# A change to a kernel

A Trainium2 kernel in raw Bass. Each change is traced through the code before it is run; then its result is given, and at the end why.

## The inputs

From the reference program:

~~~python
kernel_name = 'mk_metaformer_d4_conv_nhwc768_r4_ae4983'
~~~

The reference program's inputs, by name, type and shape:

~~~text
x: float32 [4, 16, 16, 192]
L0_conv_qkv_w: float32 [144, 48]
L0_conv_proj_w: float32 [192, 192]
L0_conv_proj_b: float32 [192]
L0_ffn_Wg: float32 [3, 192]
L0_ffn_W1: float32 [3, 192, 768]
L0_ffn_b1: float32 [3, 768]
L0_ffn_W2: float32 [3, 768, 192]
L0_ffn_b2: float32 [3, 192]
L1_conv_w1: complex64 [4, 48, 48]
L1_conv_b1: complex64 [4, 48]
L1_conv_w2: complex64 [4, 48, 48]
L1_conv_b2: complex64 [4, 48]
L1_conv_Wb: float32 [192, 192]
L1_conv_bb: float32 [192]
L1_ffn_w_router: float32 [192, 8]
L1_ffn_wi: float32 [8, 192, 768]
L1_ffn_wo: float32 [8, 768, 192]
L2_conv_w_qkv: float32 [576, 192]
L2_conv_b_qkv: float32 [576]
L2_conv_lora_A: float32 [12, 192]
L2_conv_lora_B: float32 [576, 12]
L2_conv_w_proj: float32 [192, 192]
L2_conv_b_proj: float32 [192]
L2_conv_rel_pos_h: float32 [31, 16]
L2_conv_rel_pos_w: float32 [31, 16]
L2_ffn_Wg: float32 [192, 8]
L2_ffn_W1: float32 [8, 192, 768]
L2_ffn_b1: float32 [8, 768]
L2_ffn_W2: float32 [8, 768, 192]
L2_ffn_b2: float32 [8, 192]
L3_conv_qkv_w: float32 [192, 576]
L3_conv_qkv_b: float32 [576]
L3_conv_FacTu_w: float32 [192, 16]
L3_conv_q_facts_w: float32 [16, 16]
L3_conv_v_facts_w: float32 [16, 16]
L3_conv_FacTv_w: float32 [16, 192]
L3_conv_rel_pos_h: float32 [95, 16]
L3_conv_rel_pos_w: float32 [95, 16]
L3_conv_proj_w: float32 [192, 192]
L3_conv_proj_b: float32 [192]
L3_ffn_Wg: float32 [3, 192]
L3_ffn_W1: float32 [3, 192, 768]
L3_ffn_b1: float32 [3, 768]
L3_ffn_W2: float32 [3, 768, 192]
L3_ffn_b2: float32 [3, 192]
~~~

## The kernel

This version passes the check below. Parts that the changes do not touch are left out, as marked.

~~~python
import itertools
from contextlib import ExitStack
import numpy as np
import concourse.bass as bass
from concourse import mybir
F32 = mybir.dt.float32
F32R = mybir.dt.float32r
I32 = mybir.dt.int32
U32 = mybir.dt.uint32
ALU = mybir.AluOpType
ACT = mybir.ActivationFunctionType
AX_X = mybir.AxisListType.X
P = 128
D = 192
D2 = D - 128
HC = 96
IMGS = 4
SIDE = 16
IMG_TOK = SIDE * SIDE
TOK = IMGS * IMG_TOK
TILES = TOK // P
HEADS = 12
HD = 16
# ... lines 24 to 28 left out
HALF_HEADS = HEADS // 2
# ... lines 30 to 34 left out
CAPACITY = 40
E_TOP1, E_MOE = 3, 8
DMA = 16
START = 1
CHUNKS = 3
# ... lines 40 to 43 left out
SLOTS_CAPPED = CHUNKS * 112
SLOTS_MAX = CHUNKS * P
# ... lines 46 to 50 left out
PER_QUARTER = TILES // QUARTERS
class Chain:
    def __init__(self, eng, sem):
        self.eng, self.sem, self.count, self.base = eng, sem, 0, None
# ... lines 55 to 59 left out
        self.before, self.per, self.count, self.base = self.count, per, 0, i * per + self.count
# ... lines 61 to 63 left out
class Net:
    def __init__(self, nc, ctx, dram):
# ... lines 66 to 85 left out
        self.w2 = sb("w2", [P, 2, FCH, D])
        self.b1 = sb("b1", [P, 2, FCH])
        self.b2 = sb("b2", [P, 2, D])
        self.area = sb("area", [P, 2 * FCH * TOK])
        self.hidden = self.area[:, :].rearrange("p (b f t) -> p b f t", b=2, f=FCH)
        self.psum = ctx.enter_context(nc.psum_tensor("psum", [P, 8, 512], F32))
        self.rel = self.area[0:HC, 0:2 * SIDE * HC].rearrange("p (n a b) -> p n a b", n=2, a=SIDE)
# ... lines 93 to 101 left out
        self.rel_pick = sb("rel_pick", [2 * SIDE - 1, IMG_TOK])
        self.head_mask = sb("head_mask", [HC, 6])
        self.q_dram = nc.dram_tensor("q_scratch", [2, 2, 3, HC, IMGS, IMG_TOK], F32, kind="Internal").ap()
        self.k_dram = nc.dram_tensor("k_scratch", [2, 2, HC, IMGS, IMG_TOK], F32, kind="Internal").ap()
# ... lines 106 to 111 left out
        self.o_dram = nc.dram_tensor("o_scratch", [IMGS, HEADS, IMG_TOK, HD], F32, kind="Internal").ap()
    def sb(self, name, shape, dt=F32):
        return self.ctx.enter_context(self.nc.sbuf_tensor(name, shape, dt))
    def sem(self, name):
        self.sems.append(self.nc.alloc_semaphore(name))
        return self.sems[-1]
# ... lines 118 to 124 left out
        self.local = tag == "l0"
# ... lines 126 to 128 left out
        self.bq = net.sb(tag + "_bq", [HC, 2, 2])
# ... lines 130 to 132 left out
class Preparation:
    def __init__(self, net, l0, l2, l3, fourier):
        self.net, self.l2, self.l3 = net, l2, l3
# ... lines 136 to 158 left out
        half = TILES // 2
        x = d["x"].rearrange("(t p) c -> p t c", p=P)
        self.first = [(net.x_res[:, half * n:half * (n + 1), :], x[:, half * n:half * (n + 1), :]) for n in range(2)]
# ... lines 162 to 172 left out
        ps = self.net.psum
# ... lines 174 to 186 left out
    def low_rank_sums(self, dve):
        ps, done = self.net.psum, self.lowrank_ps
        dve.wait_ge(self.loaded, DMA * len(self.third))
        for k in range(2):
            for piece in range(2):
                dve.wait_ge(done, 2 * k + piece + 1)
                w = self.l2.w[:, k, 288 * piece:288 * (piece + 1)]
                dve.tensor_tensor(w, ps[0:HC, 1 + 2 * k + piece, 0:288], w, ALU.add).then_inc(self.added, 1)
# ... lines 195 to 197 left out
        for k in range(2):
            for n in range(2):
                dve.wait_ge(done, 8 + 2 * k)
                w = self.l3.w[:, k, 2 * D * n:2 * D * n + D]
                dve.tensor_tensor(w, ps[0:HC, 6 + k, D * n:D * (n + 1)], w, ALU.add).then_inc(self.added, 1)
def load_input(net, l0, prep):
    nc = net.nc
    first = DMA * len(prep.first)
# ... lines 206 to 228 left out
class Norm:
    BANKS = (0, 1), (4, 5), (3, 6), (0, 1)
    def __init__(self, net, n, gate=None, split=False):
        tag = f"ln{n}"
        self.net, self.which, self.gate, self.split = net, n % 2, gate, split
# ... lines 234 to 245 left out
        net = self.net
# ... lines 247 to 252 left out
        net = self.net
# ... lines 254 to 270 left out
        net = self.net
# ... lines 272 to 281 left out
        net = self.net
        for half in range(2):
# ... lines 284 to 287 left out
    def route(self, pe, q):
        net, gate = self.net, self.gate
        if q == 0:
            pe.wait_ge(gate.loaded, DMA * len(gate.loads))
# ... lines 292 to 301 left out
        net = self.net
# ... lines 303 to 305 left out
    def take_turned(self, act, q, banks):
        net = self.net
        for half in range(2):
            act.wait_ge(self.turned, 2 * q + half + 1)
            act.copy(net.x_chan[:, half, IMG_TOK * q:IMG_TOK * (q + 1)],
                     net.psum[0:HC, banks[half], 0:IMG_TOK]).then_inc(self.x_chan_ready, 1)
# ... lines 312 to 321 left out
        net, tiles = self.net, slice(2 * q, 2 * q + 2)
# ... lines 323 to 325 left out
        net, tiles = self.net, slice(2 * q, 2 * q + 2)
# ... lines 327 to 329 left out
def layer_norm(net, norm, first=None, start=()):
# ... lines 331 to 347 left out
def start_loads(net, queue, loads, loaded):
    with net.nc.allow_non_contiguous_dma(reason="a few bias rows"):
        for dst, src in loads:
            queue.dma_start(dst, src).then_inc(loaded, DMA)
# ... lines 352 to 354 left out
class Parts:
    def __init__(self, net):
        area, flat = net.area, "p b k f -> p (b k f)"
        w1, w2 = (w[0:HC].rearrange(flat) for w in (net.w1[:, :, :, :], net.w2[:, :, :, :]))
        spare = net.x_norm[0:HC].rearrange("p t c -> p (t c)")[:, 0:TOK]
        wide = "p (h t) -> p h t"
        def at(n):
            first = 2 * SIDE * HC + TOK * n
            return area[0:HC, first:first + 2 * TOK].rearrange(wide, h=2)
        last_of_rel = area[0:HC, 2 * SIDE * HC - TOK:2 * SIDE * HC]
        after = 2 * SIDE * HC + 8 * TOK
# ... lines 366 to 371 stand in the diff
        low = [at(4), *self.rel_values, self.keys]
        self.high = [[h.bitcast(F32R) for h in of] for of in high]
        self.low = [[of[:, n, :] for n in range(2)] for of in low]
        self.values = [[of[:, n, :] for n in range(2)] for of in (self.query, *self.rel_values, self.keys)]
KEY = 3
def attention(net, m, prep=None):
    nc, ps, tag = net.nc, net.psum, m.tag
# ... lines 379 to 386 stand in the diff
    const_loaded = sem(tag + "_const_loaded")
    v_set = sem(tag + "_v_set")
    looked, scored, mixed_ps, turned = (sem(f"{tag}_{n}") for n in ("looked", "scored", "mixed_psum", "turned"))
    max_ready, shift_ready = sem(tag + "_max_ready"), sem(tag + "_shift_ready")
    max_known = sem(tag + "_max_known") if m.local else max_ready
# ... lines 392 to 396 left out
    kinds = 1 if m.local else 3
    per_load = DMA * 6
    consts = DMA * (2 + (GROUPS if m.local else 0))
# ... lines 400 to 403 left out
    units = [(kind, half, 0, IMGS) for kind in range(kinds) for half in range(2)]
# ... lines 405 to 408 left out
    query, rel_h, rel_w = (v.rearrange("p h t -> p (h t)").rearrange("p (n a b) -> p n a b", a=SIDE, b=SIDE)
                           for v in (parts.query, *parts.rel_values))
    def store(eng, kind, half, part, first, last, done):
        dst = net.k_dram[part, half] if kind == KEY else net.q_dram[part, half, kind]
        src = (parts.high, parts.low)[part][kind][half]
        src = src.bitcast(F32) if part == 0 else src
        eng.dma_start(dst[:, first:last, :], src.rearrange("p (i t) -> p i t", i=IMGS)[:, first:last, :]).then_inc(done, DMA)
    def load_queries(eng, i, piece):
        half, (first, last) = piece // 2, PIECES[piece]
        for at, part, of in ((0, 0, kinds), (K0, 1, kinds), (QROWS, 0, 1)):
            src = net.q_dram[part, half, 0:of, :, i, :].rearrange("k (c n) t -> (k c) n t", n=HALF_HEADS)
            eng.dma_start(q_parts[at:at + HD * of, first:last, :].bitcast(F32),
                          src[:, first - HALF_HEADS * half:last - HALF_HEADS * half, :]).then_inc(loaded[piece], DMA)
    def load_keys(eng, i, piece):
        half, (first, last) = piece // 2, PIECES[piece]
        for at, part in ((0, 0), (K0, 0), (QROWS, 1)):
            src = net.k_dram[part, half, :, i, :].rearrange("(c n) t -> c n t", n=HALF_HEADS)
            eng.dma_start(k_parts[at:at + HD, first:last, :].bitcast(F32),
                          src[:, first - HALF_HEADS * half:last - HALF_HEADS * half, :]).then_inc(loaded[piece], DMA)
    def take_high(act, first, last):
        for kind, half, i, end in units[first:last]:
            at = slice(IMG_TOK * i, IMG_TOK * end)
            act.copy(parts.high[kind][half][:, at], parts.values[kind][half][:, at]).then_inc(high_sb, 1)
    def take_low(dve, first, last):
        for n in range(first, last):
            kind, half, i, end = units[n]
            at = slice(IMG_TOK * i, IMG_TOK * end)
            dve.wait_ge(high_sb, n + 1)
# ... lines 437 to 446 stand in the diff
                                net.x_chan[:, k, 512 * tc:512 * (tc + 1)], start=(k == 0), stop=(k == 1))
            ins.then_inc(qk_ps, 1)
        for b in range(4):
# ... lines 450 to 461 stand in the diff
        for b in range(4):
            if not m.local:
                pe.wait_ge(rel_h_sb, b + 1)
            channels(1, b % 2, b // 2, 4 + b)
        if m.local:
            pe.wait_ge(q_sb, 4)
# ... lines 468 to 477 left out
    def project_scalar(act):
        for b in range(4):
            half, tc = b // 2, b % 2
            act.wait_ge(qk_ps, b + 1)
            dst, src = parts.query[:, half, 512 * tc:512 * (tc + 1)], ps[0:HC, b, :]
            if m.local:
                dst = dst.rearrange("p (i c t) -> p i c t", i=2, c=2)
                src = src.rearrange("p (i t c) -> p i c t", i=2, c=2)
            act.activation(dst, src, ACT.Identity, bias=m.bq[:, 0, half:half + 1]).then_inc(q_sb, 1)
        act.wait_ge(q_sb, 4)
        take_high(act, 0, 2)
        if not m.local:
            for b in range(4):
                act.wait_ge(rel_ps, b + 1)
                act.copy(rel_h[:, :, REL * b:REL * (b + 1), :],
                         ps[0:HC, 4 + b, :].rearrange("p (a n b) -> p n a b", a=REL, b=SIDE)).then_inc(rel_h_sb, 1)
# ... lines 494 to 506 left out
    def project_vector(dve):
        def keys(b):
            half, tc = b % 2, b // 2
            dve.wait_ge(qk_ps, 4 + b + 1)
            dve.tensor_scalar(parts.keys[:, half, 512 * tc:512 * (tc + 1)], ps[0:HC, 4 + b, :],
                              m.bq[:, 1, half:half + 1], 0.25, ALU.add, ALU.mult).then_inc(k_sb, 1)
        def values(first):
            for b in (first, first + 1):
                dve.wait_ge(v_ps, b + 1)
                dve.tensor_tensor(net.v_tok[:, 2 * b:2 * b + 2, :],
# ... lines 517 to 529 stand in the diff
                dve.wait_ge(rel_ps, 4 + b + 1)
                dve.tensor_copy(rel_w[:, :, :, REL * b:REL * (b + 1)].rearrange("p n a b -> p (n a) b"),
                                ps[0:HC, b, :].rearrange("p (w n) -> p n w", w=REL)).then_inc(rel_w_sb, 1)
                if b < 2:
# ... lines 534 to 536 left out
        if not m.local:
# ... lines 538 to 569 left out
    with nc.Block() as block:
# ... lines 571 to 613 left out
        def _(pe):
            def query(h, c=None):
# ... lines 616 to 720 left out
        def _(dve):
# ... lines 722 to 741 left out
            def finish(i, g):
                dve.wait_ge(turned, i * GROUPS + (g + 1))
                heads = ps[:, 7, 0:IMG_TOK].rearrange("p (c n x) -> p c n x", c=2, n=GH)
                sums, inv = net.row_sum[:, group(g), :], net.inv_sum[:, group(g), :]
                src = heads[:, :, :, HD].rearrange("p c n -> p n c")
                if m.local:
# ... lines 748 to 751 left out
                    src = sums
# ... lines 753 to 779 left out
        def _(pool):
# ... lines 781 to 786 left out
            def store_heads(i, g):
                pool.wait_ge(mixed_sb, i * GROUPS + (g + 1))
                src = tiles_of(net.mixed, i).rearrange("p t c -> p (t c)")[
                    :, 2 * HD * GH * g:2 * HD * GH * (g + 1)].rearrange("p (n x) -> p n x", n=GH)
                dst = net.o_dram[bass.ds(i, 1), group(g), :, :].rearrange("i n (p t) c -> p (i n) (t c)", t=2)
                pool.dma_start(dst, src).then_inc(stored, DMA)
# ... lines 793 to 815 left out
            for a, b in ((HD, QROWS), (K0 + HD, P)):
                pool.dma_start(k_parts[a:b, :, :].bitcast(F32), net.onehot_dram[a:b, :].rearrange(
                    "r (u t) -> r u t", u=1).to_broadcast([b - a, HEADS, IMG_TOK])).then_inc(const_loaded, DMA)
            for g in range(GROUPS if m.local else 0):
                pool.dma_start(q_parts[HD:QROWS, group(g), :].bitcast(F32),
                               net.near_dram[:, g:g + 1, :].to_broadcast([2 * SIDE, GH, IMG_TOK])).then_inc(const_loaded, DMA)
# ... lines 822 to 837 left out
def attention_output(net, m, norm, start=()):
    nc, ps, tag = net.nc, net.psum, m.tag
# ... lines 840 to 844 left out
    with nc.Block() as block:
        @block.sync
        def _(sp):
            for loads, loaded in start:
                start_loads(net, sp, loads, loaded)
            if m.local:
                for q in range(2):
                    src = net.o_dram[2 * q:2 * q + 2].rearrange("i n t c -> (i n t c)").rearrange(
                        "(t p c) -> p t c", p=P, c=D)
                    sp.dma_start(net.mixed[:, 4 * q:4 * q + 4, :], src).then_inc(reread, DMA)
# ... lines 855 to 879 left out
        def _(dve):
            for b in range(4):
                dve.wait_ge(out_ps, b + 1)
                res = net.x_res[:, 2 * b:2 * b + 2, :]
                dve.tensor_tensor(res, ps[:, out_banks[b], 0:2 * D].rearrange("p (t c) -> p t c", t=2), res,
                                  ALU.add).then_inc(norm.res_ready, 1)
# ... lines 886 to 900 left out
        self.w2 = sb("fourier_w2", [HC, 2, 3, HC])
        self.b2 = sb("fourier_b2", [BHALF, 2, D])
# ... lines 903 to 920 left out
def fourier_mixer(net, f, before, norm, start=()):
    nc, ps = net.nc, net.psum
# ... lines 923 to 935 left out
    with nc.Block() as block:
# ... lines 937 to 1002 left out
        def _(dve):
            before.vector(dve)
            dve.tensor_scalar(f.w2[:, :, 0, :], f.w2[:, :, 2, :], -1.0, None, ALU.mult).then_inc(own, 1)
            for n in range(8):
                dve.wait_ge(spec_sb, n + 1)
                dve.tensor_scalar(f.spec_turn[:, n, 0, :], f.spec[:, n, 1, :], -1.0, None,
                                  ALU.mult).then_inc(spec_turned, 1)
# ... lines 1010 to 1020 left out
            for i in range(IMGS):
                dve.wait_ge(out_ps, i + 1)
                res = net.x_res[:, 2 * i:2 * i + 2, :]
                dve.tensor_tensor(res, ps[:, 2 * i, 0:2 * D].rearrange("p (t c) -> p t c", t=2), res,
                                  ALU.add).then_inc(norm.res_ready, 1)
# ... lines 1026 to 1031 left out
        def _(pool):
# ... lines 1033 to 1035 left out
            nc.gpsimd.dma_start(every, net.zeros[:, :, :].to_broadcast([P, E_MOE * SLOTS_MAX // P, ROW])).then_inc(slots_zeroed, DMA)
            nc.gpsimd.dma_start(net.sum_dram[TOK:, :].rearrange("(n p) f -> p n f", p=P),
                                net.zeros[:, :, 0:D].to_broadcast([P, SLOTS_MAX // P, D])).then_inc(slots_zeroed, DMA)
            pool.wait_ge(before.normed, PAIRS_OF_TILES)
            nc.gpsimd.tensor_tensor(net.x_res[:, :, :], net.x_res[:, :, :],
                                    f.bb[:, :, :].to_broadcast([P, TILES, D]), ALU.add).then_inc(bias_in, 1)
            pool.wait_ge(slots_zeroed, 2 * DMA)
def top1_feed_forward(net, tag, gate, prep=None, out=None):
    nc, ps, d = net.nc, net.psum, net.dram
    sb, sem = net.sb, net.sem
# ... lines 1046 to 1066 left out
    y_ps = sem(tag + "_y_psum")
# ... lines 1068 to 1070 left out
    with nc.Block() as block:
        @block.sync
        def _(sp):
# ... lines 1074 to 1079 left out
            def load_second(e, b):
                sp.dma_start(net.w2[:, b, :, :], w2_d[bass.ds(e, 1)].rearrange("e (k p) f -> p (e k) f", p=P)).then_inc(second_loaded[b], DMA)
                sp.dma_start(net.b2[:, b, :], b2_d[bass.ds(e, 1)].to_broadcast([P, D])).then_inc(second_loaded[b], DMA)
# ... lines 1083 to 1087 left out
            with sp.Fori(1, IMGS // 2) as j:
                for b in range(2):
                    sp.wait_ge(hidden_sb, START + j * (2 * FCH) + (b - 1) * FCH)
                    e = load_first(2 * j + b, b)
                    sp.wait_ge(y_added, START + 2 * j + (b - 1))
# ... lines 1093 to 1095 left out
            if out is not None:
                for i in (IMGS - 2, IMGS - 1):
                    sp.wait_ge(y_added, START + i + 1)
# ... lines 1099 to 1101 left out
        def _(pe):
# ... lines 1103 to 1109 left out
            pe.sem_inc(y_ps, START)
            pe.wait_ge(diff_ready, 1)
            def hidden_products(i, b):
                pe.wait_ge(first_loaded[b], (i - b) * DMA + 2 * DMA)
                if not isinstance(i, int) or i >= 1:
                    pe.wait_ge(hidden_sb, START + (i - 1) * FCH)
# ... lines 1116 to 1122 left out
            def output_products(i, b):
                pe.wait_ge(hidden_sb, START + i * FCH + FCH)
                pe.wait_ge(y_added, START + (i - b))
# ... lines 1126 to 1130 left out
                ins.then_inc(y_ps, 1)
# ... lines 1132 to 1140 left out
        def _(act):
            act.wait_ge(diff_ready, 1)
            act.activation(expd[:, :, :], logits[:, :, :], ACT.Exp).then_inc(exp_ready, 1)
            act.sem_inc(hidden_sb, START)
            with act.Fori(0, IMGS // 2) as j:
                for b in range(2):
                    act.wait_ge(first_loaded[b], j * (2 * DMA) + 2 * DMA)
                    act.wait_ge(y_ps, START + j * 2)
                    for fc in range(FCH):
                        act.wait_ge(hidden_ps, j * (2 * FCH) + (FCH * b + fc // 2 * 2 + 2))
                        act.activation(net.hidden[:, b, fc, 0:IMG_TOK],
                                       ps[:, 3 * b + fc // 2, IMG_TOK * (fc % 2):IMG_TOK * (fc % 2 + 1)],
                                       ACT.Gelu, bias=net.b1[:, b, fc:fc + 1]).then_inc(hidden_sb, 1)
        @block.vector
        def _(dve):
            dve.sem_inc(y_added, START)
# ... lines 1157 to 1159 left out
            each = [P, IMGS, E_TOP1]
# ... lines 1161 to 1164 left out
            dve.wait_ge(gate.loaded, DMA * len(gate.loads))
# ... lines 1166 to 1174 left out
            dve.tensor_tensor(logits[:, :, :], logits[:, :, :], most.to_broadcast(each), ALU.subtract).then_inc(diff_ready, 1)
# ... lines 1176 to 1181 left out
            dve.tensor_scalar(pick[:, :], first.rearrange("p i u -> p (i u)"), float(E_TOP1), None, ALU.add).then_inc(picked, 1)
            if prep:
                prep.low_rank_sums(dve)
            with dve.Fori(0, IMGS // 2) as j:
                chain.enter(j, 2)
                for b in range(2):
                    i = 2 * j + b
                    dve.wait_ge(y_ps, START + i + 1)
# ... lines 1190 to 1194 left out
                    dve.scalar_tensor_tensor(out=res, in0=y, scalar=small[:, 2, bass.ds(i, 1), 0], in1=res,
                                             op0=ALU.mult, op1=ALU.add).then_inc(y_added, 1)
                chain.leave(IMGS // 2)
class Gate:
    def __init__(self, net, tag, experts):
# ... lines 1200 to 1203 left out
        if experts == E_MOE:
            each = [P, TILES, E_MOE]
# ... lines 1206 to 1211 left out
            self.loads += [(net.upto[:, 0, :], d["upto"]), (self.token[:, :], d["token"]),
                           (self.slot_number[:, :], d[tag + "_slot_number"]), (self.spare[:, :, :], d[tag + "_spare"]),
                           (self.places[:, :, :], d["places"][0:spread].rearrange("(a u c) -> a u c", a=1, u=1).to_broadcast([P, 1, spread])),
                           (self.base[:, :, :], d[tag + "_base"].rearrange("(a t) e -> a t e", a=1).to_broadcast(each))]
class Experts:
    def __init__(self, net):
        free = net.area.shape[1]
        def cut(rows, n):
# ... lines 1220 to 1222 left out
            return net.area[0:rows, free:free + n]
        self.hidden = cut(P, FCH * SLOTS_MAX).rearrange("p (f s) -> p f s", f=FCH)
        self.y = cut(P, 2 * CHUNKS * D).rearrange("p (b c f) -> p b c f", b=2, c=CHUNKS)
        rest = free
        self.rows = cut(P, 2 * CHUNKS * ROW).rearrange("p (b c f) -> p b c f", b=2, c=CHUNKS)
        spare = net.k_parts[:, :, :].rearrange("p n t -> p (n t)")[:, 3 * SLOTS_MAX:]
        self.high = spare[:, 0:TILES * D].rearrange("p (t f) -> p t f", t=TILES)
        self.low = net.sb("tokens_low", [P, TILES, D], F32R)
        shift = net.shift.rearrange("p a b c t -> p (a b c t)")
        self.is_slot = [spare[:, TILES * D:TILES * D + SLOTS_MAX], *(shift[:, SLOTS_MAX * n:SLOTS_MAX * (n + 1)] for n in range(2))]
# ... lines 1233 to 1239 stand in the diff
    with_bias = capacity is None
    R = slots // CHUNKS
    used = slots if capacity is None else TILES * capacity
    w1_parts = net.q_parts[:, :, :].rearrange("p n t -> p (n t)").rearrange("p (a f) -> p a f", a=4)
    x_parts = net.k_parts[:, :, :].rearrange("p n t -> p (n t)")[:, 0:3 * used].rearrange("p (a s) -> p a s", a=3)
    base, spare, upto = gate.base, gate.spare, net.upto
    logits, expd, number, tmp, kept, before = (
        sb(f"{tag}_{n}", each) for n in ("logits", "expd", "number", "tmp", "kept", "before"))
# ... lines 1248 to 1254 left out
    trash = sb(tag + "_trash", [P, CHUNKS])
    left = sb(tag + "_left", [P, E_MOE, 1])
    filled = sb(tag + "_filled", [P, E_MOE, CHUNKS])
    row_weight, row_token = (sb(f"{tag}_{n}", [P, 2, CHUNKS]) for n in ("row_weight", "row_token"))
    row_index = sb(tag + "_row_index", [P, 2, CHUNKS], U32)
    every_weight = sb(tag + "_every_weight", [P, E_MOE, CHUNKS])
# ... lines 1261 to 1270 left out
    round_begun = sem(tag + "_round_begun")
# ... lines 1272 to 1284 left out
    y_ps = sem(tag + "_y_psum")
    y_sb = sem(tag + "_y_sbuf")
    y_added, added = sem(tag + "_y_added"), sem(tag + "_added")
    round_ended = sem(tag + "_round_ended")
    extra_ready = sem(tag + "_extra_ready")
    extra_ps = sem(tag + "_extra_psum")
# ... lines 1291 to 1296 stand in the diff
    ADDS = CHUNKS * DMA
    w1_d, w2_d = d[tag + "_w1"], d[tag + "_w2"]
    W1_LOADS, W2_LOADS = 3, 3 if with_bias else 1
    PAIRS = E_MOE // 2
    sorted_rows = net.sorted_dram[0:E_MOE * slots, :].rearrange("(e s) f -> e s f", e=E_MOE)
    chunked = "e (c p) f -> p (e c) f"
    def each_round(eng, body):
        if capacity is not None:
# ... lines 1305 to 1307 left out
        count = eng.value_load(rounds[0:1, 0:1], min_val=1, max_val=-(-TOK // slots))
        with eng.Fori(0, count) as r:
            body(r)
    def each_expert(eng, body, first=0, last=E_MOE):
# ... lines 1312 to 1314 left out
    def rows_of(e, k):
        size = (P, D2)[k]
        if capacity is None:
# ... lines 1318 to 1323 stand in the diff
        return r * PAIRS + (e // 2 if isinstance(e, int) else (e - b) // 2)
    with nc.Block() as block:
        @block.sync
        def _(sp):
            def load_w1(e, b):
                for first, size, at, k in ((0, P, 0, 0), (P, D2, 0, 1), (P, D2, D2, 1)):
                    sp.dma_start(net.w1[at:at + size, b, k, :], w1_d[bass.ds(e, 1), first:first + size, :].rearrange(
                        "e p f -> p (e f)")).then_inc(w1_loaded[b], DMA)
            def load_w2(e, b):
                sp.dma_start(net.w2[:, b, :, :], w2_d[bass.ds(e, 1)].rearrange("e (k p) f -> p (e k) f", p=P)).then_inc(w2_loaded[b], DMA)
                if with_bias:
                    sp.dma_start(net.b1[:, b, :], d[tag + "_b1"][bass.ds(e, 1)].rearrange("e p k -> p (e k)")).then_inc(w2_loaded[b], DMA)
                    sp.dma_start(net.b2[:, b, :], d[tag + "_b2"][bass.ds(e, 1)].to_broadcast([P, D])).then_inc(w2_loaded[b], DMA)
# ... lines 1337 to 1343 stand in the diff
                if capacity is None:
                    sp.wait_ge(dispatched, r * (2 * TILES * DMA) + 2 * TILES * DMA)
                    for e in range(2):
                        load_rows(e, e)
                with sp.Fori(1, PAIRS) as j:
                    for b in range(2):
                        e = 2 * j + b
                        sp.wait_ge(low_ready, START + job(r, e) - 1)
                        load_w1(e, b)
                        if capacity is None:
# ... lines 1354 to 1360 stand in the diff
            tiles = "(t p) f -> p t f"
            sp.dma_start(net.sum_dram[0:TOK, :].rearrange(tiles, p=P), net.x_res[:, :, :]).then_inc(sum_begun, DMA)
            each_round(sp, one_round)
            for q in range(QUARTERS):
                rows = slice(PER_QUARTER * P * q, PER_QUARTER * P * (q + 1))
                sp.dma_start(net.x_res[:, PER_QUARTER * q:PER_QUARTER * (q + 1), :],
                             net.sum_dram[rows, :].rearrange(tiles, p=P)).then_inc(reloaded[q], DMA)
        @block.tensor
        def _(pe):
# ... lines 1370 to 1372 left out
            if capacity is not None:
# ... lines 1374 to 1380 left out
            if capacity is not None:
# ... lines 1382 to 1399 left out
            pe.sem_inc(turned, START)
            pe.sem_inc(y_ps, START)
# ... lines 1402 to 1408 left out
            def pick_rows(r, e):
                for t in range(TILES):
                    pe.wait_ge(slots_marked, START + (r * PICKED_BY_PRODUCT + e) * TILES + (t + 1))
                    for k, size in enumerate((P, D2)):
                        for n, part in enumerate((x.high, x.low)):
                            ins = pe.matmul(ps[0:size, k, 0:used], part[:, t, P * k:P * k + size], x.is_slot[t % 3],
                                            start=(t == 0 and n == 0), stop=(t == TILES - 1 and n == 1))
                    ins.then_inc(slots_used if t < TILES - 1 else turned, 1)
            def expert(r, e, b, turn_next=True):
                n = job(r, e)
                pe.wait_ge(low_ready, START + n + 1)
                for fc in range(FCH):
                    pe.wait_ge(hidden_sb, HIDDEN_BANKS + n * FCH + fc - (HIDDEN_BANKS - 1))
                    out = ps[:, 2 + (2 * b + fc) % HIDDEN_BANKS, 0:used]
                    w = w1_parts[:, :, P * fc:P * (fc + 1)]
# ... lines 1424 to 1427 left out
                    ins = pe.matmul(out, w[:, 3, :], x_parts[:, 2, :], start=False, stop=True)
                    ins.then_inc(hidden_ps, 1)
                if turn_next and isinstance(e, int) and e + 1 < PICKED_BY_PRODUCT:
# ... lines 1431 to 1446 stand in the diff
                if turn_next:
                    pick_rows(r, 0)
                    for first in range(PICKED_BY_PRODUCT):
                        expert(r, first, first % 2)
                    first += 1
                each_expert(pe, lambda e, b: expert(r, e, b, turn_next), first, E_MOE - 2)
# ... lines 1453 to 1458 stand in the diff
            act.wait_ge(diff_ready, 1)
            act.activation(expd[:, :, :], logits[:, :, :], ACT.Exp).then_inc(exp_ready, 1)
            act.sem_inc(hidden_sb, HIDDEN_BANKS)
# ... lines 1462 to 1464 left out
            def high_rows(r, e):
                if capacity is None:
                    act.wait_ge(turned, START + job(r, e) + 1)
# ... lines 1468 to 1472 left out
            if capacity is not None:
                high_w1(0, 0, 0)
                for t in range(TILES):
                    act.wait_ge(spread_ps, 2 * t + 1)
                    act.copy(x.all[:, 0, :, t, :], ps[:, 2 * (t % 3), 0:E_MOE * CAPACITY].rearrange(
# ... lines 1478 to 1480 left out
            def expert(r, e, b):
# ... lines 1482 to 1484 left out
                for fc in range(FCH):
                    act.wait_ge(hidden_ps, n * FCH + (fc + 1))
                    act.activation(x.hidden[:, fc, 0:used], ps[:, 2 + (2 * b + fc) % HIDDEN_BANKS, 0:used], ACT.Relu,
                                   bias=net.b1[:, b, fc:fc + 1] if with_bias else 0.0).then_inc(hidden_sb, 1)
# ... lines 1489 to 1501 left out
        def _(dve):
            dve.sem_inc(low_ready, START)
            dve.sem_inc(y_sb, START)
            dve.sem_inc(row_known, START)
            dve.sem_inc(slots_marked, START)
            dve.sem_inc(added, BEFORE)
# ... lines 1508 to 1519 left out
            def low_w1(r, e, b):
                dve.wait_ge(high_ready, 2 * job(r, e) + 1)
                dve.tensor_tensor(w1_parts[:, 1:4:2, :], net.w1[:, b, :, :], w1_parts[:, 0:3:2, :], ALU.subtract)
            def low_rows(r, e):
                dve.wait_ge(high_ready, 2 * job(r, e) + 2)
# ... lines 1525 to 1531 left out
            dve.tensor_tensor(L, lps, most.to_broadcast(each), ALU.subtract).then_inc(diff_ready, 1)
# ... lines 1533 to 1538 left out
            dve.tensor_tensor(K, A, B, ALU.add).then_inc(hot_ready, 1)
# ... lines 1540 to 1548 left out
            dve.wait_ge(gate.loaded, DMA * len(gate.loads))
            dve.tensor_copy(net.x_norm[:, :, D], gate.token[:, :]).then_inc(extra_ready, 1)
# ... lines 1551 to 1554 left out
            if capacity is not None:
# ... lines 1556 to 1575 left out
                for first, last in ((0, CHUNKS - 1), (CHUNKS - 1, CHUNKS)):
                    size, n = sizes[first], last - first
# ... lines 1578 to 1585 left out
            if capacity is None:
                step(dve.tensor_copy(before[:, :, :], counts[1]))
                reach = 1
                src, dst = before, kept
                while reach < TILES:
                    dve.tensor_copy(dst[:, 0:reach, :], src[:, 0:reach, :])
                    step(dve.tensor_tensor(dst[:, reach:, :], src[:, reach:, :], src[:, 0:TILES - reach, :], ALU.add))
                    src, dst, reach = dst, src, 2 * reach
# ... lines 1594 to 1601 left out
                dve.sem_inc(counted, 1)
# ... lines 1603 to 1613 left out
            def mark_slots(r, e):
                dve.wait_ge(turned, START + job(r, e))
                for t in range(TILES):
                    if t >= 3:
                        dve.wait_ge(slots_used, (r * PICKED_BY_PRODUCT + e) * (TILES - 1) + (t - 2))
                    dve.tensor_scalar(x.is_slot[t % 3], gate.places[:, 0, :], kept[:, t, e:e + 1], None,
                                      ALU.is_equal).then_inc(slots_marked, 1)
            def know_rows(r, e, b):
                dve.wait_ge(added, BEFORE + job(r, e) - 1)
                one = slice(e, e + 1) if isinstance(e, int) else bass.ds(e, 1)
                if capacity is not None:
                    dve.tensor_copy(row_weight[:, b:b + 1, :], every_weight[:, one, :])
# ... lines 1626 to 1629 left out
                dve.tensor_copy(row_weight[:, b, :], x.rows[:, b, :, weight].rearrange("p c u -> p (c u)"))
                dve.tensor_tensor(row_token[:, b:b + 1, :], x.rows[:, b:b + 1, :, D], filled[:, one, :], ALU.mult).then_inc(row_masked, 1)
                dve.wait_ge(row_masked, job(r, e) + 1)
                dve.scalar_tensor_tensor(out=row_index[:, b, :], in0=row_token[:, b, :], scalar=float(ABSENT),
                                         in1=trash[:, :], op0=ALU.add, op1=ALU.min).then_inc(row_known, 1)
            def results(r, e, b):
                if with_bias:
# ... lines 1637 to 1655 stand in the diff
                    at, ok, row, w = place, keep[:, :, :], slot[:, :, :], now[:, :, :]
                    step(dve.tensor_scalar(ok, at, float(slots), None, ALU.is_le))
                    step(dve.scalar_tensor_tensor(out=ok, in0=at, scalar=0.0, in1=ok, op0=ALU.is_gt, op1=ALU.mult))
                    step(dve.tensor_tensor(row, at, first_slot, ALU.add))
                    step(dve.tensor_tensor(row, row, ok, ALU.mult))
                    step(dve.tensor_tensor(w, ok, spare[:, :, :], ALU.mult))
                    step(dve.tensor_tensor(w, spare[:, :, :], w, ALU.subtract))
                    dve.tensor_tensor(to_row[:, :, :], row, w, ALU.add).then_inc(rows_picked, 1)
                    dve.wait_ge(rows_picked, r + 1)
                    step(dve.tensor_scalar(at, at, float(slots), None, ALU.subtract))
                    number_of = gate.slot_number[:, :].rearrange("p (u c) -> p u c", u=1).to_broadcast([P, E_MOE, CHUNKS])
                    step(dve.tensor_tensor(filled[:, :, :], number_of, left[:, :, :].to_broadcast([P, E_MOE, CHUNKS]), ALU.is_lt))
                    step(dve.tensor_scalar(left[:, :, :], left[:, :, :], float(slots), None, ALU.subtract))
                    dve.wait_ge(slots_marked, START + r * (PICKED_BY_PRODUCT * TILES))
                    step(dve.tensor_scalar(K, K, float(slots), None, ALU.subtract))
# ... lines 1671 to 1675 left out
                if capacity is None:
# ... lines 1677 to 1681 left out
                each_expert(dve, next_and_this, 0, E_MOE - 2)
                next_and_this(E_MOE - 2, 0)
                know_rows(r, E_MOE - 1, 1)
                results(r, E_MOE - 1, 1)
# ... lines 1686 to 1699 stand in the diff
                pool.sem_inc(added, 1)
            def one_round(r):
                if capacity is None:
                    pool.wait_ge(rows_picked, r + 1)
                    pool.sem_inc(round_begun, 1)
# ... lines 1705 to 1711 left out
def metaformer(nc, dram, out):
    with ExitStack() as ctx:
        net = Net(nc, ctx, dram)
        l0, l2, l3 = (Mixer(net, t) for t in ("l0", "l2", "l3"))
# ... lines 1716 to 1720 left out
        prep = Preparation(net, l0, l2, l3, fourier)
        load_input(net, l0, prep)
        norm = Norm(net, 0)
        layer_norm(net, norm, first=(prep.second, prep.loaded_second), start=[(prep.second, prep.loaded_second)])
        attention(net, l0, prep)
        norm, gate = Norm(net, 1), Gate(net, "f0", E_TOP1)
        attention_output(net, l0, norm, [(gate.loads, gate.loaded)])
        top1_feed_forward(net, "f0", gate, prep)
        net.recycle_semaphores()
        gate = Gate(net, "f1", E_MOE)
# ... lines 1731 to 1744 stand in the diff
        attention_output(net, l3, norm, [(gate.loads, gate.loaded)])
        top1_feed_forward(net, "f3", gate, out=out)
        net.recycle_semaphores()
def constants():
    pos = np.arange(IMG_TOK)
    row, col = pos // SIDE, pos % SIDE
    s = np.arange(SIDE)
    onehot = np.concatenate([s[:, None] == row, s[:, None] == col]).astype(np.float32)
    onehot_rows = np.zeros((P, IMG_TOK), np.float32)
    for first in (HD, 64 + HD):
        onehot_rows[first:first + 2 * SIDE] = onehot
    near = np.empty((2 * SIDE, GROUPS, IMG_TOK), np.float32)
    pad = np.empty((GROUPS, IMG_TOK), np.float32)
    for g in range(GROUPS):
        dil = g + 1
        for n, at in enumerate((row, col)):
            gap = np.abs(s[:, None] - at)
            near[SIDE * n:SIDE * (n + 1), g] = np.where((gap == 0) | (gap == dil), 0.0, -BIG)
        rows, cols = ((1 + (a >= dil) + (a < SIDE - dil)) for a in (row, col))
        pad[g] = 9 - rows * cols
    near = near.reshape(2 * SIDE, GROUPS, P, 2).transpose(0, 1, 3, 2).reshape(2 * SIDE, GROUPS, IMG_TOK)
    pad_tok = np.ascontiguousarray(pad.reshape(GROUPS, P, 2).transpose(1, 0, 2))
    r = np.arange(2 * SIDE - 1)[:, None, None]
    rel_pick = (r == s[:, None] - s[None, :] + SIDE - 1).reshape(2 * SIDE - 1, IMG_TOK).astype(np.float32)
# ... lines 1769 to 1793 left out
def laid_out(inp):
# ... lines 1795 to 1821 left out
    b1, b2 = (a[f"L1_conv_b{n}"].view(np.float32).reshape(D, 2) for n in (1, 2))
# ... lines 1823 to 1844 left out
~~~

## The check

Each version is built for the chip and then run in the instruction-level simulator with its race detector on. The run must end, and the outputs must be finite and agree with the reference within bounds. A version can fail by a data race, a semaphore race, a deadlock, NaN or inf, wrong values, a read of memory that it has not written, or a refusal by the build. The simulator fills memory that was never written with NaN and refuses most reads of bytes that still belong to an earlier tile.

## Change 1, to the kernel above

~~~diff
--- before.py
+++ after.py
@@ -366,6 +366,7 @@
         self.query = at(0)
         self.rel_values = [at(6), w1[:, 0:2 * TOK].rearrange(wide, h=2)]
         self.keys = w2[:, 0:2 * TOK].rearrange(wide, h=2)
+        self.query_by_column = w2[:, 0:2 * TOK].rearrange("p (h b a) -> p h b a", h=2, b=SIDE)
         two, rel_w_high = at(2), at(0)
         k_high = [last_of_rel, w1[:, 2 * TOK:3 * TOK]]
         high = [[two[:, n, :] for n in range(2)], [area[0:HC, after:after + TOK], spare], [rel_w_high[:, n, :] for n in range(2)], k_high]
@@ -379,8 +380,8 @@
     sem = net.sem
     parts = Parts(net)
     qk_ps, q_sb, k_sb = (sem(f"{tag}_{n}") for n in ("qk_psum", "q_sbuf", "k_sbuf"))
+    q_by_column = sem(tag + "_q_by_column")
     v_ps, v_sb = sem(tag + "_v_psum"), sem(tag + "_v_sbuf")
-    table_ps, table_sb = sem(tag + "_table_psum"), sem(tag + "_table_sbuf")
     rel_ps, rel_h_sb, rel_w_sb = (sem(f"{tag}_{n}") for n in ("rel_psum", "rel_h_sbuf", "rel_w_sbuf"))
     high_sb, low_sb = sem(tag + "_high_sbuf"), sem(tag + "_low_sbuf")
     loaded = [sem(f"{tag}_heads_loaded{n}") for n in range(len(PIECES))]
@@ -437,10 +438,6 @@
             dve.tensor_tensor(parts.low[kind][half][:, at], parts.values[kind][half][:, at], parts.high[kind][half][:, at],
                               ALU.subtract).then_inc(low_sb, 1)
     def project_tensor(pe):
-        if not m.local:
-            for n in range(2):
-                pe.matmul(ps[0:HC, 6 + n, 0:IMG_TOK], m.rel_rows[:, n, :], net.rel_pick[:, :],
-                          start=True, stop=True).then_inc(table_ps, 1)
         def channels(j, half, tc, bank):
             for k in range(2):
                 ins = pe.matmul(ps[0:HC, bank, :], m.w[:, k, D * j + HC * half:D * j + HC * (half + 1)],
@@ -450,12 +447,13 @@
             channels(0, b // 2, b % 2, b)
         if not m.local:
             pe.wait_ge(q_sb, 4)
-            pe.wait_ge(table_sb, 2)
             for kind in range(2):
+                if kind == 1:
+                    pe.wait_ge(q_by_column, 4)
                 for b in range(4):
                     for n in range(REL):
                         pos = REL * b + n
-                        q = query[:, :, pos, :] if kind == 0 else query[:, :, :, pos]
+                        q = query[:, :, pos, :] if kind == 0 else parts.query_by_column[:, :, pos, :]
                         ins = pe.matmul(ps[0:HC, 4 * (1 - kind) + b, P * n:P * (n + 1)], net.rel[:, kind, pos, :], q,
                                         start=True, stop=True)
                     ins.then_inc(rel_ps, 1)
@@ -517,13 +515,13 @@
                                   ps[:, 2 + b, 0:2 * D].rearrange("p (t c) -> p t c", t=2),
                                   m.bv[:, :, :].to_broadcast([P, 2, D]), ALU.add).then_inc(v_sb, 1)
         if not m.local:
-            for n in range(2):
-                dve.wait_ge(table_ps, n + 1)
-                each = [HC, IMG_TOK, HALF_HEADS]
-                dve.tensor_tensor(net.rel[:, n, :, :].rearrange("p a (b j) -> p (a b) j", j=HALF_HEADS),
-                                  ps[0:HC, 6 + n, 0:IMG_TOK].rearrange("p (m u) -> p m u", u=1).to_broadcast(each),
-                                  net.head_mask[:, :].rearrange("p (u j) -> p u j", u=1).to_broadcast(each),
-                                  ALU.mult).then_inc(table_sb, 1)
+            rows = 512 // SIDE
+            for b in range(4):
+                half, tc = b // 2, b % 2
+                dve.wait_ge(qk_ps, b + 1)
+                dve.tensor_scalar(parts.query_by_column[:, half, :, rows * tc:rows * (tc + 1)],
+                                  ps[0:HC, b, :].rearrange("p (a b) -> p b a", b=SIDE), m.bq[:, 0, half:half + 1], None,
+                                  ALU.add).then_inc(q_by_column, 1)
         take_low(dve, 0, 2)
         if not m.local:
             for b in range(4):
@@ -1233,7 +1231,18 @@
         free = rest
         self.all = cut(P, 2 * E_MOE * TILES * CAPACITY).rearrange("p (k e t c) -> p k e t c", k=2, e=E_MOE, t=TILES)
         self.spread = cut(P, 2 * E_MOE * CAPACITY).rearrange("p (b e c) -> p b e c", b=2, e=E_MOE)
-def moe_feed_forward(net, tag, slots, capacity, gate, norm):
+def table_products(net, m, pe, table_ps):
+    for n in range(2):
+        ins = pe.matmul(net.psum[0:HC, 2, IMG_TOK * n:IMG_TOK * (n + 1)], m.rel_rows[:, n, :], net.rel_pick[:, :], start=True, stop=True)
+    ins.then_inc(table_ps, 1)
+def table_of_heads(net, dve, table_ps):
+    dve.wait_ge(table_ps, 1)
+    for n in range(2):
+        each = [HC, IMG_TOK, HALF_HEADS]
+        dve.tensor_tensor(net.rel[:, n, :, :].rearrange("p a (b j) -> p (a b) j", j=HALF_HEADS),
+                          net.psum[0:HC, 2, IMG_TOK * n:IMG_TOK * (n + 1)].rearrange("p (m u) -> p m u", u=1).to_broadcast(each),
+                          net.head_mask[:, :].rearrange("p (u j) -> p u j", u=1).to_broadcast(each), ALU.mult)
+def moe_feed_forward(net, tag, slots, capacity, gate, norm, following):
     nc, ps, d = net.nc, net.psum, net.dram
     sb, sem, x = net.sb, net.sem, net.experts
     each = [P, TILES, E_MOE]
@@ -1291,6 +1300,7 @@
     row_masked, row_known = sem(tag + "_row_masked"), sem(tag + "_row_known")
     bias_added = sem(tag + "_bias_added")
     sum_begun = sem(tag + "_sum_begun")
+    table_ps = sem(tag + "_table_psum")
     slots_marked, slots_used = sem(tag + "_slots_marked"), sem(tag + "_slots_used")
     reloaded = [sem(f"{tag}_reloaded{q}") for q in range(QUARTERS)]
     sizes = [R] * (CHUNKS - 1) + [used - R * (CHUNKS - 1)]
@@ -1318,6 +1328,8 @@
             return ps[0:size, k, 0:used]
         every = x.all[0:size, k, e:e + 1, :, :] if isinstance(e, int) else x.all[0:size, k, bass.ds(e, 1), :, :]
         return every.rearrange("p e t c -> p (e t c)")
+    def products_of(c, size):
+        return ps[0:size, 6 + c % 2, D * (c // 2):D * (c // 2 + 1)]
     def job(r, e):
         return r * E_MOE + e
     def pair(r, e, b):
@@ -1337,7 +1349,7 @@
             def load_rows(e, b):
                 sp.dma_start(x.rows[0:R, b, :, :], sorted_rows[bass.ds(e, 1)].rearrange(chunked, c=CHUNKS)).then_inc(rows_loaded[b], DMA)
             def one_round(r):
-                sp.wait_ge(y_sb, START + 2 * job(r, 0))
+                sp.wait_ge(y_sb, START + CHUNKS * job(r, 0))
                 for e in range(2):
                     load_w1(e, e)
                     load_w2(e, e)
@@ -1354,7 +1366,7 @@
                             sp.wait_ge(turned, START + job(r, e) - 1)
                             sp.wait_ge(row_known, START + job(r, e) - 1)
                             load_rows(e, b)
-                        sp.wait_ge(y_sb, START + 2 * job(r, e) - 2)
+                        sp.wait_ge(y_sb, START + CHUNKS * job(r, e) - CHUNKS)
                         load_w2(e, b)
                 sp.wait_ge(added, BEFORE + r * E_MOE + E_MOE)
                 sp.sem_inc(round_ended, 1)
@@ -1431,16 +1443,17 @@
                     pick_rows(r, e + 1)
                 elif turn_next:
                     turn_rows(r, e + 1, 1 - b)
-                pe.wait_ge(y_sb, START + 2 * n)
+                pe.wait_ge(y_sb, START + CHUNKS * n)
                 pe.wait_ge(w2_loaded[b], pair(r, e, b) * (W2_LOADS * DMA) + W2_LOADS * DMA)
                 for c in range(CHUNKS):
+                    if c == 2:
+                        pe.wait_ge(y_sb, START + CHUNKS * n + 1)
                     for fc in range(FCH):
                         if c == 0:
                             pe.wait_ge(hidden_sb, HIDDEN_BANKS + n * FCH + (fc + 1))
-                        ins = pe.matmul(ps[0:R, 6 + c // 2, D * (c % 2):D * (c % 2 + 1)], x.hidden[:, fc, R * c:R * (c + 1)],
+                        ins = pe.matmul(products_of(c, R), x.hidden[:, fc, R * c:R * (c + 1)],
                                         net.w2[:, b, fc, :], start=(fc == 0), stop=(fc == FCH - 1))
-                    if c > 0:
-                        ins.then_inc(y_ps, 1)
+                    ins.then_inc(y_ps, 1)
             def one_round(r):
                 turn_next = capacity is None
                 first = 0
@@ -1453,6 +1466,7 @@
                 expert(r, E_MOE - 2, 0, turn_next)
                 expert(r, E_MOE - 1, 1, turn_next=False)
             each_round(pe, one_round)
+            table_products(net, following, pe, table_ps)
             norm.tensor(pe)
         @block.scalar
         def _(act):
@@ -1637,19 +1651,14 @@
                     dve.wait_ge(w2_loaded[b], pair(r, e, b) * (W2_LOADS * DMA) + W2_LOADS * DMA)
                 dve.wait_ge(row_known, START + job(r, e) + 1)
                 dve.wait_ge(added, BEFORE + job(r, e) - 1)
-                for bank, chunks in ((6, 2), (7, CHUNKS - 2)):
-                    first = 2 * (bank - 6)
-                    dve.wait_ge(y_ps, START + 2 * job(r, e) + (bank - 5))
-                    y = x.y[0:R, b, first:first + chunks, :]
-                    sums = ps[0:R, bank, 0:chunks * D].rearrange("p (c f) -> p c f", c=chunks)
+                for c, size in enumerate(sizes):
+                    dve.wait_ge(y_ps, START + CHUNKS * job(r, e) + (c + 1))
+                    y, src = x.y[0:size, b, c, :], products_of(c, size)
                     if with_bias:
-                        dve.tensor_tensor(y, sums, net.b2[0:R, b:b + 1, :].to_broadcast([R, chunks, D]), ALU.add).then_inc(bias_added, 1)
-                        dve.wait_ge(bias_added, 2 * job(r, e) + (bank - 5))
-                    for c in range(first, first + chunks):
-                        size = sizes[c]
-                        src = x.y[0:size, b, c, :] if with_bias else sums[0:size, c - first, :]
-                        ins = dve.tensor_scalar(x.y[0:size, b, c, :], src, row_weight[0:size, b, c:c + 1], None, ALU.mult)
-                    ins.then_inc(y_sb, 1)
+                        dve.tensor_tensor(y, src, net.b2[0:size, b, :], ALU.add).then_inc(bias_added, 1)
+                        dve.wait_ge(bias_added, CHUNKS * job(r, e) + (c + 1))
+                        src = y
+                    dve.tensor_scalar(y, src, row_weight[0:size, b, c:c + 1], None, ALU.mult).then_inc(y_sb, 1)
             def one_round(r):
                 if capacity is None:
                     chain.enter(r, ROUND_STEPS)
@@ -1686,14 +1695,14 @@
                 if capacity is None:
                     assert chain.count == ROUND_STEPS
             each_round(dve, one_round)
+            table_of_heads(net, dve, table_ps)
             norm.vector(dve, reloaded)
         @block.gpsimd
         def _(pool):
             def add_rows(r, e, b):
                 for c, size in enumerate(sizes):
-                    if c != 1:
-                        pool.wait_ge(y_sb, START + 2 * job(r, e) + (2 if c else 1))
-                        pool.sem_inc(round_begun, 1)
+                    pool.wait_ge(y_sb, START + CHUNKS * job(r, e) + (c + 1))
+                    pool.sem_inc(round_begun, 1)
                     pool.indirect_dma_start(net.sum_dram[:, :], bass.IndirectOffsetOnAxis(ap=row_index[0:size, b, c:c + 1], axis=0),
                                             x.y[0:size, b, c, :], None, compute_op=ALU.add).then_inc(y_added, DMA)
                 pool.wait_ge(y_added, job(r, e) * ADDS + ADDS)
@@ -1731,14 +1740,14 @@
         norm = Norm(net, 3, gate)
         fourier_mixer(net, fourier, Norm(net, 2), norm, [(gate.loads, gate.loaded)])
         norm = Norm(net, 4)
-        moe_feed_forward(net, "f1", SLOTS_CAPPED, CAPACITY, gate, norm)
+        moe_feed_forward(net, "f1", SLOTS_CAPPED, CAPACITY, gate, norm, l2)
         net.recycle_semaphores()
         attention(net, l2)
         gate = Gate(net, "f2", E_MOE)
         norm = Norm(net, 5, gate, split=True)
         attention_output(net, l2, norm, [(gate.loads, gate.loaded)])
         norm = Norm(net, 6)
-        moe_feed_forward(net, "f2", SLOTS_MAX, None, gate, norm)
+        moe_feed_forward(net, "f2", SLOTS_MAX, None, gate, norm, l3)
         net.recycle_semaphores()
         attention(net, l3)
         norm, gate = Norm(net, 7), Gate(net, "f3", E_TOP1)
~~~

### Trace

1. Hunks in order.
- `Parts`: new view `query_by_column` [HC, 2, 16, 64] over the same `w2` bytes as `keys`.
- `attention`: semaphore `q_by_column` added, `table_ps` and `table_sb` removed.
- `project_tensor`: table matmuls into banks 6 and 7 removed, with `pe.wait_ge(table_sb, 2)`. Kind 1 waits `q_by_column` 4 and reads `query_by_column`.
- `project_vector`: table multiply removed. Four `tensor_scalar` now read `ps[0:HC, b, :]`, b = 0..3, and write `query_by_column`.
- New `table_products` (PE, bank 2) and `table_of_heads` (DVE, writes `net.rel`).
- `moe_feed_forward`: new `table_ps`, `products_of` (bank `6 + c % 2`), and `y_ps`, `y_sb`, `bias_added` counted 3 per job instead of 2 on SP, PE, DVE and Pool.
- Table functions called after `each_round`; `l2` and `l3` passed as `following`.

2. Run order. `attention(net, l0, prep)` is local, so the `not m.local` hunks are inactive there. The first changed code met is `moe_feed_forward` "f1", then `attention(net, l2)`.

3. Layout of `products_of`. c=0 is bank 6, columns 0:192. c=1 is bank 7, columns 0:192. c=2 is bank 6, columns 192:384. Can PE write c=2 while DVE reads c=0 in bank 6? PE waits `y_sb >= START + 3n + 1`, raised by the `tensor_scalar` that ends c=0. With bias, the PSUM read is the earlier `tensor_tensor`, which `bias_added` orders before it. That wait closes the question. DVE reads c=1 in bank 7 while PE writes bank 6, and these are different banks. The `start=True` of c=2 clears written-bits of bank 6, but the c=0 group is finished and read by then.

4. Counts per job n, START = 1. `y_ps` rises 3 per job. DVE waits 1+3n+(c+1): n=0 gives 2, 3, 4; n=3 gives 11, 12, 13; n=7 gives 23, 24, 25 = 1+24. PE waits `y_sb >= 1+3n` before c=0, so all three reads of job n-1 are done before banks 6 and 7 are rewritten. `bias_added` waits 3n+c+1 give 1, 2, 3 for n=0, one increment each. No cycle arises: DVE c=0 needs only PE c=0 and waits that the old code also held (`row_known`, `added`, `w2_loaded`).

5. SP. `load_w2(e, b)` overwrites the slot of job n-2. The wait `1 + 3n - 3` = 1+3(n-1) means jobs 0..n-2 finished on DVE: e=2 waits 4, e=7 waits 19. That covers both PE's `w2` reads and DVE's `b2` reads. The round-start wait 1+3·8r is 25 for r=1, the full previous round.

6. Pool. It waits 1+3n+(c+1) before each scatter of chunk c, matching DVE's increment. `round_begun` now rises 3 per job instead of 2. The lines that might wait on it are left out, so nothing is concluded from it.

7. `table_products` writes bank 2, rows 0:96, columns 0:512, after the last expert. Hidden products use bank `2 + (2b + fc) % HIDDEN_BANKS`, so bank 2 is among them, and ACT reads it. For the last expert PE waited `hidden_sb >= HIDDEN_BANKS + n*FCH + (fc+1)` for every fc at c=0, so all of ACT's Relu reads had completed. PE's own writes stay in order, since the Trainium skill, "PSUM — Partial Sum Buffer", states that matmuls start and complete in program order. The second `start=True` clears bits only, so columns 0:256 keep their data, and one increment on the last matmul covers both. `norm.tensor` follows on PE; `BANKS` lists (0,1), (4,5), (3,6), with no bank 2, but its body is left out.

8. `table_of_heads` writes `net.rel` = `area[0:96, 0:3072]`. `net.hidden` views the whole `area` as 2·FCH·1024 columns. `Experts` cuts `x.hidden`, `x.y`, `x.rows`, `x.all` starting from `free = area.shape[1]`, and the body of `cut` is partly left out, so an overlap with columns 0:3072 cannot be formed here. The two writes cover `rel[:, 0]` and `rel[:, 1]`, disjoint, and read PSUM after `table_ps >= 1`. They carry no increment; the reader is PE in a later `nc.Block`, and the block's closing behaviour is not printed. The loads of `m.rel_rows`, `rel_pick` and `head_mask` are left out as well.

9. `query_by_column` and `keys` share bytes. DVE writes the former for b = 0..3; PE reads it in kind 1 after `q_by_column >= 4`. `keys(b)` waits `qk_ps >= 4 + b + 1`, raised by `channels(1, ...)`, which PE issues after all kind-1 matmuls. In-order completion closes this overwrite. Shapes agree: destination [96, 16, 32], source `(a b) -> b a` of 512 gives [96, 16, 32]. The moving operand `[:, :, pos, :]` is 2×64 = 128 columns, ordered (half, image, row) as `query[:, :, :, pos]` was.

10. PE's kind-1 writes go to bank `4*(1-1) + b` = 0..3. They follow `q_sb >= 4` (ACT's reads) and `q_by_column >= 4` (DVE's reads), so the write side is ordered.

11. The two readers of banks 0..3. ACT: `act.wait_ge(qk_ps, b + 1)`, then `act.activation(dst, src, ...)` with `src = ps[0:HC, b, :]`. DVE, new: `dve.wait_ge(qk_ps, b + 1)`, then `tensor_scalar` from `ps[0:HC, b, :]`. Is either ordered after the other? For b=0 both are released when `qk_ps` reaches 1, and both read bank 0, partitions 0..95, three quadrants, all 512 columns. The same holds at 2, 3, 4 for banks 1, 2, 3. The DVE loop holds no wait on `q_sb`, and ACT's loop holds no wait on `q_by_column`. The new loop stands directly under `if not m.local:` after the definition of `values`, so no earlier DVE wait in `project_vector` is printed that reaches ACT's progress. The Trainium skill, "PSUM — Partial Sum Buffer", states that two engines on one bank and quadrant at once raise a collision error, a ScalarE read against a VectorE read included, and that colliding readers mostly get wrong data. This is raw Bass, so nothing adds the wait. Before the change, DVE read these banks only after `rel_ps >= 5`, which followed `q_sb >= 4`. The pair of reads is unordered on every schedule.

12. Weighing. Steps 3 to 5, 7, 9 and 10 close on printed waits. Steps 6 and 8 rest partly on lines left out and show no fault in what is printed. Step 11 shows ACT and DVE reading banks 0..3 with only the shared `qk_ps` wait, first in `attention(net, l2)`. The forecast is failure by a PSUM bank conflict, counted as a data race.

Verdict before the run: it fails with a data race (chance of passing: 22 in 100).

### Result

The version failed with a data race.

~~~text
PsumBankConflict: PSUM bank conflict (core 0): Activation READ(psum) and the earlier DVE READ(psum) both use PSUM bank 0, partitions 0-31, and nothing orders them: the earlier instruction is DVE instruction #479 and engine Activation is only synchronized with DVE instructions through #478.
Prior Instruction I-4472 : DVE TensorScalarPtr wait:S[l2_qk_psum]>=1 out=[dt.float32@w2_set:[[2304, 96], [64, 16], [1, 32]]] in=[dt.float32@psum_set:[[4096, 96], [1, 16], [16, 32]], dt.float32@l2_bq_set:[[4, 96], [1, 1]]] op0=AluOpType.add reverse0=False op1=AluOpType.bypass reverse1=False apply_transpose=False is_tensor_scalar_addr=False is_scalar_tensor_tensor=False is_tensor_tensor_scan=False negate_second_output=False  update:S[l2_q_by_column]++1
Current Instruction I-4283 : ACT Activation wait:S[l2_qk_psum]>=1 out=[dt.float32@area_set+3072:[[12288, 96], [1, 512]]] in=[dt.float32@psum_set:[[4096, 96], [1, 512]], dt.float32@l2_bq_set:[[4, 96], [1, 1]], 1, 0] func=ActivationFunctionType.Identity  update:S[l2_q_sbuf]++1
~~~

## Trying a fix

Step 11 found this: DVE `TensorScalarPtr` I-4472 and ACT `Activation` I-4283 both wait only for `l2_qk_psum` >= 1 and read bank 0. DVE must wait for `q_sb`, which ACT raises after reading bank b; the one loop line covers all four banks.

~~~diff
--- before.py
+++ after.py
@@ -519,5 +519,5 @@
             for b in range(4):
                 half, tc = b // 2, b % 2
-                dve.wait_ge(qk_ps, b + 1)
+                dve.wait_ge(q_sb, b + 1)
                 dve.tensor_scalar(parts.query_by_column[:, half, :, rows * tc:rows * (tc + 1)],
                                   ps[0:HC, b, :].rearrange("p (a b) -> p b a", b=SIDE), m.bq[:, 0, half:half + 1], None,
~~~

ACT's increment b + 1 of `q_sb` completes its read of bank b and follows `qk_ps` >= b + 1, so DVE's read comes after both the ACT read and the matmul. ACT's printed loop needs nothing from `q_by_column`, so no cycle shows, and PE still waits for 4 before refilling banks 0 to 3. The remaining risk is a second fault in the code not yet reached, such as `net.rel` meeting another view of `area`, or the second `moe_feed_forward`. Chance of passing: 88 in 100.

The patched version passed the check.

The run confirms the cause and the patch for the simulator; the patched version was not run on a chip. The patch cures the fault, and in exchange DVE's read of a bank no longer may overlap ACT's. "DVE must wait for `q_sb`" is too strong: ACT waiting for `q_by_column` instead would also part the reads. The printed lines show no second fault, and no run tested the other hunks alone.

## Why change 1 failed

The deciding rule is the one that step 11 takes from the Trainium skill, "PSUM — Partial Sum Buffer". Before the change, the printed DVE copy into `rel_w` reached bank b only after `rel_ps >= 4 + b + 1`, and PE raised that count behind `pe.wait_ge(q_sb, 4)`, after ACT's four reads. A chip would be harmed when the reads overlap: that page reports status 1004 and mostly wrong read data (not run here).

The trace in hindsight. Step 11 decided it, and it holds on the pair of reads. Its side remark that DVE read these banks before the change only after `rel_ps >= 5` passes over the printed `values`, which reads `ps[:, 2 + b, 0:2 * D]` behind `v_ps`; where it is called is left out. Step 2 calls "f1" the first changed code met, but `attention(net, l0, prep)` already builds the changed `Parts` and allocates `q_by_column`. Step 12 lists step 7 as closed on printed waits, though step 7 itself notes that the body of `norm.tensor` is left out. None of this weighs on the forecast. Steps 6, 7 and 8 rested partly on left-out lines (`round_begun`, `norm.tensor`, `cut`, the block's close, the table loads). The patched version keeps those hunks unchanged, which settles these doubts for the simulator's check only. The trace named no second fault.

To carry over. In raw Bass, when a change adds an engine's read or write of a PSUM bank, list every engine that touches that bank and quadrant and check that semaphores, directly or through a chain, order each pair of accesses by different engines; a shared wait on the matmul's semaphore does not order two readers.
